# Retimed per-unit schedule of the projection, MLP and key-maxima pieces, with the transposed query input staged in the output tile

A Trainium2 kernel in raw Bass, reviewed for correctness before it was run.

## The reference

~~~python
import numpy as np
import jax
import jax.numpy as jnp
def _softmax(x, axis=-1):
    return jax.nn.softmax(x, axis=axis)
def _gelu(x):
    return jax.nn.gelu(x, approximate=True)
def _silu(x):
    return jax.nn.silu(x)
def _sigmoid(x):
    return jax.nn.sigmoid(x)
def _layernorm(x, axis=-1, eps=1e-05):
    m = jnp.mean(x, axis=axis, keepdims=True)
    v = jnp.var(x, axis=axis, keepdims=True)
    return (x - m) / jnp.sqrt(v + eps)
def _scatter_add(tgt, idx, src, axis=0):
    return tgt.at[idx].add(src)
def _segment_sum(src, seg, n):
    return jax.ops.segment_sum(src, seg, n)
kernel_name = 'mk_xattn_seq_d2_seqx_r8_60ec42'
def setup_inputs(seed: int=0):
    np.random.seed(seed)
    _w = jnp.asarray
    def _rec_inputs():
        import jax
        import jax.numpy as jnp
        _rk = jax.random.key(seed)
        x = -0.0003929 + 0.9999 * jax.random.normal(jax.random.fold_in(_rk, 1), (8, 256, 256), jnp.float32)
        _lenS = 256 - jax.random.randint(jax.random.fold_in(_rk, 7), (8,), 0, max(1, 256 // 4) + 1, jnp.int32)
        _lenS2 = 1601 - jax.random.randint(jax.random.fold_in(_rk, 8), (8,), 0, max(1, 1601 // 4) + 1, jnp.int32)
        _ctx_2048P = jax.random.normal(jax.random.fold_in(_rk, 11), (8, 16, 256), jnp.float32)
        _ctx_2048c = jax.random.dirichlet(jax.random.fold_in(_rk, 511), 0.3 * jnp.ones((16,), jnp.float32), (8, 1601))
        _ctx_2048t = jnp.einsum('bsk,bkd->bsd', _ctx_2048c, _ctx_2048P)
        _ctx_2048t = _ctx_2048t * jax.lax.rsqrt(jnp.mean(jnp.square(_ctx_2048t)) + 1e-12) * 0.953939
        ctx_2048 = -8.57375e-05 + 0.999917 * (_ctx_2048t + 0.3 * jax.random.normal(jax.random.fold_in(_rk, 611), (8, 1601, 256), jnp.float32))
        _validS = jnp.arange(256)[None, :] < _lenS[:, None]
        _validS2 = jnp.arange(1601)[None, :] < _lenS2[:, None]
        _causal = jnp.tril(jnp.ones((256, 256), dtype=bool))
        mask_BxS2_bf1 = jnp.ones((8, 1601), dtype=bool)
        return (x, ctx_2048, mask_BxS2_bf1)
    x, ctx_2048, mask_BxS2_bf1 = _rec_inputs()
    def _L0_xattn_setup():
        import jax, jax.numpy as jnp
        import numpy as np
        HIDDEN = 256
        HEADS = 16
        HEAD_DIM = HIDDEN // HEADS
        LN_EPS = 1e-05
        GATE_INIT = 0.5
        def _layer_norm(x, gamma, beta):
            mu = jnp.mean(x, axis=-1, keepdims=True)
            var = jnp.mean(jnp.square(x - mu), axis=-1, keepdims=True)
            return (x - mu) * jax.lax.rsqrt(var + LN_EPS) * gamma + beta
        key = jax.random.key(seed)
        ks = jax.random.split(key, 8)
        B, T_TEXT, T_AUDIO = (4, 256, 1500)
        s = 0.02
        return {'hidden_states': jax.random.normal(ks[0], (B, T_TEXT, HIDDEN), jnp.float32), 'audio_kv': jax.random.normal(ks[1], (B, T_AUDIO, HIDDEN), jnp.float32), 'audio_attention_mask': jnp.ones((B, T_AUDIO), dtype=bool), 'Wq': jax.random.normal(ks[2], (HIDDEN, HIDDEN), jnp.float32) * s, 'Wk': jax.random.normal(ks[3], (HIDDEN, HIDDEN), jnp.float32) * s, 'Wv': jax.random.normal(ks[4], (HIDDEN, HIDDEN), jnp.float32) * s, 'Wo': jax.random.normal(ks[5], (HIDDEN, HIDDEN), jnp.float32) * s, 'ln_gamma': jnp.ones((HIDDEN,), jnp.float32), 'ln_beta': jnp.zeros((HIDDEN,), jnp.float32), 'gate': jnp.array([GATE_INIT], jnp.float32)}
    _L0_xattn_all = _L0_xattn_setup()
    _L0_xattn_in = {k: v for k, v in _L0_xattn_all.items() if k in ('Wq', 'Wk', 'Wv', 'Wo', 'ln_gamma', 'ln_beta', 'gate')}
    del _L0_xattn_all
    def _L1_xattn_setup():
        import jax, jax.numpy as jnp
        import numpy as np
        D = 256
        H = 16
        HD = D // H
        INNER = 4 * D
        EPS = 1e-05
        def layer_norm(x, w, b):
            mu = jnp.mean(x, axis=-1, keepdims=True)
            var = jnp.mean(jnp.square(x - mu), axis=-1, keepdims=True)
            return (x - mu) * jax.lax.rsqrt(var + EPS) * w + b
        key = jax.random.key(seed)
        ks = jax.random.split(key, 12)
        B, LQ, LK = (4, 128, 256)
        std = 0.02
        inp = {'hidden_states': jax.random.normal(ks[0], (B, LQ, D), jnp.float32), 'encoder_hidden_states': jax.random.normal(ks[1], (B, LK, D), jnp.float32), 'encoder_attention_mask': jnp.ones((B, LK), dtype=bool), 'ln1_w': jnp.ones((D,), jnp.float32), 'ln1_b': jnp.zeros((D,), jnp.float32), 'q_w': jax.random.normal(ks[2], (D, D), jnp.float32) * std, 'q_b': jnp.zeros((D,), jnp.float32), 'k_w': jax.random.normal(ks[3], (D, D), jnp.float32) * std, 'k_b': jnp.zeros((D,), jnp.float32), 'v_w': jax.random.normal(ks[4], (D, D), jnp.float32) * std, 'v_b': jnp.zeros((D,), jnp.float32), 'cproj_w': jax.random.normal(ks[5], (D, D), jnp.float32) * std, 'cproj_b': jnp.zeros((D,), jnp.float32), 'ln2_w': jnp.ones((D,), jnp.float32), 'ln2_b': jnp.zeros((D,), jnp.float32), 'fc_w': jax.random.normal(ks[6], (D, INNER), jnp.float32) * std, 'fc_b': jnp.zeros((INNER,), jnp.float32), 'proj_w': jax.random.normal(ks[7], (INNER, D), jnp.float32) * std, 'proj_b': jnp.zeros((D,), jnp.float32)}
        return inp
    _L1_xattn_all = _L1_xattn_setup()
    _L1_xattn_in = {k: v for k, v in _L1_xattn_all.items() if k in ('ln1_w', 'ln1_b', 'q_w', 'q_b', 'k_w', 'k_b', 'v_w', 'v_b', 'cproj_w', 'cproj_b', 'ln2_w', 'ln2_b', 'fc_w', 'fc_b', 'proj_w', 'proj_b')}
    del _L1_xattn_all
    return {'x': x, 'ctx_2048': ctx_2048, 'mask_BxS2_bf1': mask_BxS2_bf1, 'L0_xattn_Wq': _L0_xattn_in['Wq'], 'L0_xattn_Wk': _L0_xattn_in['Wk'], 'L0_xattn_Wv': _L0_xattn_in['Wv'], 'L0_xattn_Wo': _L0_xattn_in['Wo'], 'L0_xattn_ln_gamma': _L0_xattn_in['ln_gamma'], 'L0_xattn_ln_beta': _L0_xattn_in['ln_beta'], 'L0_xattn_gate': _L0_xattn_in['gate'], 'L1_xattn_ln1_w': _L1_xattn_in['ln1_w'], 'L1_xattn_ln1_b': _L1_xattn_in['ln1_b'], 'L1_xattn_q_w': _L1_xattn_in['q_w'], 'L1_xattn_q_b': _L1_xattn_in['q_b'], 'L1_xattn_k_w': _L1_xattn_in['k_w'], 'L1_xattn_k_b': _L1_xattn_in['k_b'], 'L1_xattn_v_w': _L1_xattn_in['v_w'], 'L1_xattn_v_b': _L1_xattn_in['v_b'], 'L1_xattn_cproj_w': _L1_xattn_in['cproj_w'], 'L1_xattn_cproj_b': _L1_xattn_in['cproj_b'], 'L1_xattn_ln2_w': _L1_xattn_in['ln2_w'], 'L1_xattn_ln2_b': _L1_xattn_in['ln2_b'], 'L1_xattn_fc_w': _L1_xattn_in['fc_w'], 'L1_xattn_fc_b': _L1_xattn_in['fc_b'], 'L1_xattn_proj_w': _L1_xattn_in['proj_w'], 'L1_xattn_proj_b': _L1_xattn_in['proj_b']}
def reference(x, ctx_2048, mask_BxS2_bf1, L0_xattn_Wq, L0_xattn_Wk, L0_xattn_Wv, L0_xattn_Wo, L0_xattn_ln_gamma, L0_xattn_ln_beta, L0_xattn_gate, L1_xattn_ln1_w, L1_xattn_ln1_b, L1_xattn_q_w, L1_xattn_q_b, L1_xattn_k_w, L1_xattn_k_b, L1_xattn_v_w, L1_xattn_v_b, L1_xattn_cproj_w, L1_xattn_cproj_b, L1_xattn_ln2_w, L1_xattn_ln2_b, L1_xattn_fc_w, L1_xattn_fc_b, L1_xattn_proj_w, L1_xattn_proj_b):
    import jax
    import jax.numpy as jnp
    def _L0_xattn_ref(hidden_states, audio_kv, audio_attention_mask, Wq, Wk, Wv, Wo, ln_gamma, ln_beta, gate):
        import jax, jax.numpy as jnp
        import numpy as np
        HIDDEN = 256
        HEADS = 16
        HEAD_DIM = HIDDEN // HEADS
        LN_EPS = 1e-05
        GATE_INIT = 0.5
        def _layer_norm(x, gamma, beta):
            mu = jnp.mean(x, axis=-1, keepdims=True)
            var = jnp.mean(jnp.square(x - mu), axis=-1, keepdims=True)
            return (x - mu) * jax.lax.rsqrt(var + LN_EPS) * gamma + beta
        B, Tt, D = hidden_states.shape
        Ta = audio_kv.shape[1]
        scale = HEAD_DIM ** (-0.5)
        a = _layer_norm(audio_kv, ln_gamma, ln_beta)
        Q = (hidden_states @ Wq.T).reshape(B, Tt, HEADS, HEAD_DIM).transpose(0, 2, 1, 3)
        K = (a @ Wk.T).reshape(B, Ta, HEADS, HEAD_DIM).transpose(0, 2, 1, 3)
        V = (a @ Wv.T).reshape(B, Ta, HEADS, HEAD_DIM).transpose(0, 2, 1, 3)
        scores = jnp.einsum('bhtd,bhsd->bhts', Q, K) * scale
        mask = audio_attention_mask[:, None, None, :]
        scores = jnp.where(mask, scores, jnp.float32(-jnp.inf))
        attn = jax.nn.softmax(scores, axis=-1)
        out = jnp.einsum('bhts,bhsd->bhtd', attn, V)
        out = out.transpose(0, 2, 1, 3).reshape(B, Tt, D)
        out = out @ Wo.T
        return hidden_states + jnp.tanh(gate) * out
    def _L1_xattn_ref(hidden_states, encoder_hidden_states, encoder_attention_mask, ln1_w, ln1_b, q_w, q_b, k_w, k_b, v_w, v_b, cproj_w, cproj_b, ln2_w, ln2_b, fc_w, fc_b, proj_w, proj_b):
        import jax, jax.numpy as jnp
        import numpy as np
        D = 256
        H = 16
        HD = D // H
        INNER = 4 * D
        EPS = 1e-05
        def layer_norm(x, w, b):
            mu = jnp.mean(x, axis=-1, keepdims=True)
            var = jnp.mean(jnp.square(x - mu), axis=-1, keepdims=True)
            return (x - mu) * jax.lax.rsqrt(var + EPS) * w + b
        B, LQ, _ = hidden_states.shape
        LK = encoder_hidden_states.shape[1]
        residual = hidden_states
        x = layer_norm(hidden_states, ln1_w, ln1_b)
        q = (x @ q_w + q_b).reshape(B, LQ, H, HD).transpose(0, 2, 1, 3)
        k = (encoder_hidden_states @ k_w + k_b).reshape(B, LK, H, HD).transpose(0, 2, 1, 3)
        v = (encoder_hidden_states @ v_w + v_b).reshape(B, LK, H, HD).transpose(0, 2, 1, 3)
        scale = 1.0 / np.sqrt(HD).astype(np.float32)
        scores = jnp.einsum('bhqd,bhkd->bhqk', q, k) * scale
        mask = encoder_attention_mask[:, None, None, :]
        mask_value = jnp.finfo(scores.dtype).min
        scores = jnp.where(mask, scores, mask_value)
        attn = jax.nn.softmax(scores, axis=-1)
        out = jnp.einsum('bhqk,bhkd->bhqd', attn, v)
        out = out.transpose(0, 2, 1, 3).reshape(B, LQ, D)
        out = out @ cproj_w + cproj_b
        hidden = out + residual
        residual = hidden
        y = layer_norm(hidden, ln2_w, ln2_b)
        y = jax.nn.gelu(y @ fc_w + fc_b, approximate=True)
        y = y @ proj_w + proj_b
        return residual + y
    x = _L0_xattn_ref(x, ctx_2048, mask_BxS2_bf1, L0_xattn_Wq, L0_xattn_Wk, L0_xattn_Wv, L0_xattn_Wo, L0_xattn_ln_gamma, L0_xattn_ln_beta, L0_xattn_gate)
    x = _L1_xattn_ref(x, ctx_2048, mask_BxS2_bf1, L1_xattn_ln1_w, L1_xattn_ln1_b, L1_xattn_q_w, L1_xattn_q_b, L1_xattn_k_w, L1_xattn_k_b, L1_xattn_v_w, L1_xattn_v_b, L1_xattn_cproj_w, L1_xattn_cproj_b, L1_xattn_ln2_w, L1_xattn_ln2_b, L1_xattn_fc_w, L1_xattn_fc_b, L1_xattn_proj_w, L1_xattn_proj_b)
    return x
_drawn_inputs = setup_inputs
def setup_inputs(seed=0):
    import zlib
    import numpy as np
    out = dict(_drawn_inputs(seed))
    spreads = {'L0_xattn_ln_gamma': (1.0, 0.6),
     'L0_xattn_ln_beta': (0.0, 0.8),
     'L1_xattn_ln1_w': (1.0, 0.6),
     'L1_xattn_ln1_b': (0.0, 0.8),
     'L1_xattn_q_b': (0.0, 0.8),
     'L1_xattn_k_b': (0.0, 0.8),
     'L1_xattn_v_b': (0.0, 0.267),
     'L1_xattn_cproj_b': (0.0, 0.1),
     'L1_xattn_ln2_w': (1.0, 0.6),
     'L1_xattn_ln2_b': (0.0, 0.8),
     'L1_xattn_fc_b': (0.0, 0.1),
     'L1_xattn_proj_b': (0.0, 0.1)}
    factors = {'L0_xattn_Wq': 8.0, 'L0_xattn_Wk': 8.0, 'L1_xattn_q_w': 8.0, 'L1_xattn_k_w': 8.0}
    for name, (base, spread) in spreads.items():
        noise = np.random.default_rng([zlib.crc32(name.encode()), seed]).standard_normal(out[name].shape)
        drawn = base * np.exp(spread * noise) if base else spread * noise
        out[name] = jnp.asarray(drawn.astype(out[name].dtype))
    for name, factor in factors.items():
        out[name] = (out[name] * factor).astype(out[name].dtype)
    return out
~~~

## The kernel before

This version passed the check below.

Parts that the change does not touch are left out, as marked.

~~~python
from contextlib import ExitStack
import concourse.bass as bass
from concourse import mybir
F32 = mybir.dt.float32
BF16 = mybir.dt.bfloat16
ALU = mybir.AluOpType
ACT = mybir.ActivationFunctionType
AX = mybir.AxisListType
P = 128
B, T, S, D, H, DH, FF = 8, 256, 1601, 256, 16, 16, 1024
NT = -(-S // P)
LAST = S - (NT - 1) * P
FULL = (NT - 1) * P
CH = D // P
TT = T // P
HG = 4
NG = H // HG
VW = DH + 1
FT = FF // P
PARTS = ((0, 0), (0, 1), (1, 0), (1, 1), (0, 2), (2, 0))
RP = len(PARTS) * DH
RA = RP + 1
RB = RA + 3
CW = 401
CS = 400
LN_EPS = 1e-5
MASKED = -3.0e38
GELU_A, GELU_B = 0.7978845608028654, 0.044715
UNITS = NG * NT
LOOPS = 6
EARLY = 5
CHUNKS_AT = ([[(1, 5)], [(1, 6)], [(1, 7)], [(1, 8)], [(1, 9), (1, 10)], [(1, 11), (1, 12)], [(1, 13), (1, 14)],
              [(1, 15)]] + [[(2, c)] for c in range(EARLY)])
MAXIMA_AT = {9: ("MX", 1), 22: ("MX", 2), 35: ("MX", 3), 48: ("MX", 4)}
VALUES_AT = {33: ("V", 0), 36: ("V", 1), 38: ("V", 2), 42: ("V", 3), 45: ("V", 4), 49: ("V", 5), 51: ("V", 6)}
PREP0_FIRST_AT = {10: ("T", 0), 11: ("T", 1), 12: ("T", 2), 13: ("T", 3), 14: ("T", 4), 15: ("T", 5), 16: ("T", 6),
                  17: ("K", 0, 0), 18: ("K", 0, 1), 19: ("K", 0, 2), 20: ("K", 0, 3), 21: ("XT",), 23: ("Q",),
                  24: ("K", 1, 0), 25: ("K", 1, 1), 28: ("K", 1, 2), 30: ("K", 1, 3)} | VALUES_AT
PREP0_AT = {2: ("T", 0), 4: ("T", 1), 6: ("T", 2), 7: ("T", 3), 8: ("T", 4), 10: ("T", 5), 11: ("T", 6),
            12: ("K", 0, 0), 14: ("K", 0, 1), 16: ("K", 0, 2), 18: ("K", 0, 3), 19: ("XT",), 20: ("Q",),
            23: ("K", 1, 0), 25: ("K", 1, 1), 28: ("K", 1, 2), 30: ("K", 1, 3)} | VALUES_AT
PREP1_AT = {1: ("T", 0), 2: ("T", 1), 4: ("T", 2), 6: ("T", 3), 7: ("T", 4), 11: ("T", 5), 12: ("T", 6),
            14: ("K", 0, 0), 15: ("K", 0, 1), 17: ("K", 0, 2), 18: ("K", 0, 3), 20: ("XT",), 21: ("Q",),
            23: ("K", 1, 0), 25: ("K", 1, 1), 28: ("K", 1, 2), 30: ("K", 1, 3)} | VALUES_AT
POST0_AT = {3: ("WO", 0), 5: ("WO", 1)}
POST1_AT = {3: ("WO", 0), 5: ("WO", 1), 8: ("HT",), 10: ("FC", 0), 13: ("FC", 1), 16: ("FC", 2), 19: ("FC", 3),
            24: ("PJ", 0), 27: ("PJ", 1)}
FETCHES = ((slice(0, 8), 2), (slice(8, 12), 3), (slice(12, 16), 4))
class Block:
    def __init__(self, n0, i, prep, prep_b, post, post_b):
        self.n0, self.i, self.par = n0, i, n0 % 2
        self.n = n0 + 2 * i
        self.prep, self.prep_b, self.post, self.post_b = prep, prep_b, post, post_b
        self.attends = 0 <= n0 < 16
        at = {}
        if self.attends:
            at.update({u: m for u, m in MAXIMA_AT.items() if n0 < 15 or m[1] < NG})
        for more in ({None: {}, 0: PREP0_AT if n0 == 2 else PREP0_FIRST_AT, 1: PREP1_AT}[prep], {None: {}, 0: POST0_AT, 1: POST1_AT}[post]):
            assert not set(at) & set(more)
            at.update(more)
        if n0 < 0:
            at[100] = ("MX", NG)
        self.pieces = [at[u] for u in sorted(at)]
        self.at = {u: at[u] for u in sorted(at)}
        self.misc0 = 0
    def misc(self, piece):
        return self.misc0 + self.pieces.index(piece)
    def group(self, g):
        return 4 * self.n + g
    def split(self, o):
        return 9 * (self.n + 1) + o
    def split_ever(self, o):
        return self.n0 >= 0 or o >= 2
    def split_buffer(self, o):
        return (9 * (self.n0 + 1) + o) % 2
    def split_uses(self, o):
        return 9 * self.i + (9 * (self.n0 + 1) + o) // 2
    def uses_through(self, o, buf):
        s = 9 * (self.n0 + 1) + o
        last = s if s % 2 == buf else s - 1
        return 9 * self.i + last // 2 + 1
ORDER = {-1: (0, 0, None, 0), 0: (0, 1, None, 0), 1: (1, 0, 0, 0), 2: (0, 2, 0, 1), 3: (1, 1, 1, 0),
         14: (1, 7, 0, 7), 15: (None, 0, 1, 6), 16: (None, 0, 1, 7)}
def make_block(n0, i):
    prep, pb, post, qb = ORDER[n0]
    at_zero = {n: Block(n, 0, *ORDER[n]) for n in ORDER}
    count = {n: len(b.pieces) for n, b in at_zero.items()}
    blk = Block(n0, i, prep, pb + i, post, qb + i)
    per_loop = count[2] + count[3]
    if n0 <= 3:
        blk.misc0 = sum(count[n] for n in range(-1, n0)) + per_loop * i
    else:
        blk.misc0 = sum(count[n] for n in range(-1, 2)) + per_loop * LOOPS + sum(count[n] for n in range(14, n0))
    return blk
def walk(engine, visit):
    for n0 in (-1, 0, 1):
        visit(make_block(n0, 0))
    with engine.Fori(0, LOOPS) as i:
        for n0 in (2, 3):
            visit(make_block(n0, i))
# ... lines 101 to 106 left out
def unit_chunks(blk, u):
    if not blk.attends:
        return []
    through = NG + 2 if blk.n0 < 15 else NG
    return [(u // NT + ahead, c) for ahead, c in CHUNKS_AT[u % NT] if u // NT + ahead < through]
FIRST_CHUNKS = [(NG, c) for c in range(16)] + [(NG + 1, c) for c in range(EARLY)]
def tile_rows(j):
    return P if j < NT - 1 else LAST
def build(nc, x, ctx, mask, Wq0, Wk0, Wv0, Wo0, gamma0, beta0, gate, ln1_w, ln1_b, q_w, q_b, k_w, k_b, v_w, v_b,
          o_w, o_b, ln2_w, ln2_b, fc_w, fc_b, pj_w, pj_b, out):
    scr_k = nc.dram_tensor("scr_k", [CH, 3, P, S], BF16, kind="Internal").ap()
    scr_q = nc.dram_tensor("scr_q", [3, CH, P, T], BF16, kind="Internal").ap()
    scr_max = nc.dram_tensor("scr_max", [2, 3 * HG * TT, P], BF16, kind="Internal").ap()
    scr_mask = nc.dram_tensor("scr_mask", [B, S], BF16, kind="Internal").ap()
    scr_vb = nc.dram_tensor("scr_vb", [D], F32, kind="Internal").ap()
    scr_row = nc.dram_tensor("scr_row", [2, D], F32, kind="Internal").ap()
    es = ExitStack()
    with es:
        def sb(name, shape, dt=F32):
            return es.enter_context(nc.sbuf_tensor(name, shape, dt))
        def sem(name):
            return es.enter_context(nc.semaphore(name))
# ... lines 129 to 164 left out
        normed = sb("normed", [P, TT, D])
        x_t = sb("x_t", [P, CH, T])
        hid = sb("hid", [P, TT, D])
        z = sb("z", [P, 2, T])
# ... lines 169 to 179 left out
        p_sc = es.enter_context(nc.psum_tensor("p_sc", [P, 2, 512], F32))
        p_mx = es.enter_context(nc.psum_tensor("p_mx", [P, 2, 2, 512], F32))
        p_acc = es.enter_context(nc.psum_tensor("p_acc", [P, 512], F32))
        p_misc = es.enter_context(nc.psum_tensor("p_misc", [P, 512], F32))
# ... lines 184 to 212 left out
        misc_ready = sem("misc_ready")
        misc_saved = sem("misc_saved")
        high_ready = sem("high_ready")
        mid_ready = sem("mid_ready")
# ... lines 217 to 243 left out
        N_RAW, N_LOAD = 3 + 2 * 16, 15 + 8 + 4
        LOADED, RAW_LOADED = 16 * N_LOAD, 16 * N_RAW
# ... lines 246 to 257 left out
        STATS_AT = 36
# ... lines 259 to 267 left out
        def _(sp):
# ... lines 269 to 333 left out
            def maxima_move(blk, g):
                G = blk.group(g)
                slot = g % 2
                hold(sp, misc_saved, blk.misc(("MX", g)) + 1)
                if blk.n0 > 0 or (blk.n0 == 0 and g >= 2):
                    hold(sp, max_in, 16 * (G - 1))
# ... lines 340 to 344 left out
            def visit(blk):
# ... lines 346 to 349 left out
                if blk.n0 == 0:
                    sp.dma_start(xin[1][:, :, :], x[1].rearrange("(p t) d -> p t d", t=TT)).then_inc(x_in, 16)
                units = range(UNITS) if blk.attends else [u for u in blk.at]
                for u in units:
                    piece = blk.at.get(u)
# ... lines 355 to 357 left out
                    if piece == ("T", NT // 2) and blk.n0 < 14:
                        ctx_load(sp, next_ctx(blk), blk.misc(piece) + 1)
                    if piece == ("WO", 1) and blk.post == 0 and blk.prep == 0:
                        hold(sp, misc_saved, blk.misc(piece) + 1)
                        sp.dma_start(xin[1][:, :, :], x[blk.prep_b].rearrange("(p t) d -> p t d", t=TT)
                                     ).then_inc(x_in, 16)
                    if kind == "MX":
                        if blk.post == 1 and piece[1] == (NG if blk.n0 < 15 else NG - 1):
                            hold(sp, y_out, 16 * (blk.post_b + 1))
                        maxima_move(blk, piece[1])
                    if piece == ("PJ", 1):
                        hold(sp, misc_saved, blk.misc(piece) + 1)
                        sp.dma_start(out[blk.post_b].rearrange("(p t) d -> p t d", t=TT), y[:, :, :]
                                     ).then_inc(y_out, 16)
                    if blk.prep is not None and (u == 26 if blk.attends else piece == ("Q",)):
                        fetch_stacks(n + 1, blk, 0, blk.prep_b, blk.n0 < 0)
                    if blk.prep is not None and (u == 40 if blk.attends else piece == ("K", 1, 3)):
                        fetch_stacks(n + 1, blk, 1, blk.prep_b, blk.n0 < 0)
            walk(sp, visit)
# ... lines 377 to 380 left out
        def _(pool):
# ... lines 382 to 411 left out
            def visit(blk):
                units = range(UNITS) if blk.attends else [-1] + [u for u in blk.at]
                for u in units:
                    piece = blk.at.get(u)
                    if blk.prep == 0 and blk.n0 < 2 and u == (7 if blk.attends else -1):
                        inverse_root(mv[:, :, 1], rstd[:, :], blk.prep_b, ctx_var, ctx_eps, ctx_rstd)
                    if blk.n0 in (1, 3) and u == STATS_AT + 8:
# ... lines 419 to 421 left out
                    if blk.prep == 1 and u == 11:
                        pool.tensor_copy(kept_at(blk, blk.prep)[:, :, :], x1[:, :, :]).then_inc(kept, 1)
                    if blk.post == 1 and piece == ("WO", 1):
                        inverse_root(mv2[:, :, 1], rstd2[:, :], blk.post_b, ln_var[1], ln_eps[1], ln_rstd[1])
                        pool.wait_ge(ln_done[1], blk.post_b + 1)
# ... lines 427 to 432 left out
        def gelu_steps(blk, u, after):
            units = list(range(UNITS)) if blk.attends else list(blk.at)
            back = units.index(u) - ((1, 2, 3) if blk.attends else (0, 1, 1))[after]
            piece = blk.at.get(units[back]) if back >= 0 and blk.post == 1 else None
            return [piece[1]] if piece and piece[0] == "FC" else []
        @block.scalar
        def _(act):
# ... lines 440 to 442 left out
            act.dma_start(wpj[:, :, :], pj_w.rearrange("(f i) o -> i f o", i=P)).then_inc(loaded, 16)
            act.dma_start(mask_u, mask).then_inc(loaded, 16)
            act.wait_ge(const_made, 8)
            with nc.allow_non_contiguous_dma(reason="a bias spread over the heads' rows, once"):
                for q in range(HG):
                    act.dma_start(wo[1][32 * q:32 * q + DH, :, :],
                                  o_w.rearrange("(g q d) e -> q d g e", q=HG, d=DH)[q]).then_inc(loaded, 16)
                    act.dma_start(vb_pad[1][32 * q:32 * q + DH, :],
                                  v_b.rearrange("(g q d) -> q d g", q=HG, d=DH)[q]).then_inc(loaded, 16)
            act.dma_start(pj_bias[:, :], pj_b.unsqueeze(0).broadcast_to([P, D])).then_inc(loaded, 16)
            act.dma_start(tgate, gate.unsqueeze(0).broadcast_to([P, 1])).then_inc(loaded, 16)
            act.dma_start(y[0:1, 0, :], o_b.unsqueeze(0)).then_inc(loaded, 16)
            act.dma_start(y[0:1, 1, :], o_b.unsqueeze(0)).then_inc(loaded, 16)
            act.wait_ge(loaded, LOADED)
            act.activation(tgate, tgate, ACT.Tanh).then_inc(gate_ready, 1)
            def save_piece(blk, piece):
                kind, m = piece[0], blk.misc(piece)
                act.wait_ge(misc_ready, m + 1)
                if kind == "T":
                    k = piece[1]
                    if k < NT // 2:
                        act.activation(ctxt[:, 2 * k:2 * k + 2, :, :].rearrange("p j c s -> p (j c s)"),
                                       p_misc[:, :], ACT.Copy).then_inc(misc_saved, 1)
                    else:
                        act.activation(ctxt[:, NT - 1, :, 0:LAST],
                                       p_misc[:, 0:2 * P].rearrange("p (c s) -> p c s", c=CH)[:, :, 0:LAST],
                                       ACT.Copy).then_inc(misc_saved, 1)
                elif kind == "K":
                    o, w = split_no(piece), chunk_cols(piece[2])
                    buf = blk.split_buffer(o)
                    if blk.split_ever(o):
                        act.wait_ge(parts_out[buf], 16 * blk.split_uses(o))
                    act.activation(parts[buf][:, 0, 0:w], p_misc[:, 0:w], ACT.Identity,
                                   bias=kbias[blk.prep][:, piece[1]:piece[1] + 1]).then_inc(high_ready, 1)
                elif kind == "Q":
                    buf = blk.split_buffer(4)
                    act.wait_ge(parts_out[buf], 16 * blk.split_uses(4))
                    for c in range(CH):
                        ins = act.activation(parts[buf][:, 0, T * c:T * c + T], p_misc[:, T * c:T * c + T],
                                             ACT.Identity, bias=qbias[blk.prep][:, c:c + 1])
                    ins.then_inc(high_ready, 1)
                elif kind == "V":
                    k = piece[1]
                    dst = vals[1 - blk.par]
                    if k == 0 and blk.n0 >= 1:
                        act.wait_ge(weighed, UNITS * blk.n)
                    rows = tile_rows(2 * k)
                    js = slice(2 * k, min(2 * k + 2, NT))
                    nj = js.stop - js.start
                    act.activation(dst[0:rows, js, :, 0:DH],
                                   p_misc[0:rows, 0:D * nj].rearrange("p (j h d) -> p j h d", j=nj, h=H),
                                   ACT.Copy).then_inc(misc_saved, 1)
                elif kind in ("XT", "HT"):
                    act.activation(x_t[:, :, :].rearrange("p c t -> p (c t)"), p_misc[:, :], ACT.Copy
                                   ).then_inc(misc_saved, 1)
                elif kind == "FC":
                    k, b = piece[1], blk.post_b
                    if k:
                        act.wait_ge(gelu_ready, 4 * b + k)
                    for a in range(2):
                        f = 2 * k + a
                        ins = act.activation(z[:, a, :], p_misc[:, T * a:T * a + T], ACT.Identity,
                                             bias=fcbias[:, f:f + 1])
                    ins.then_inc(misc_saved, 1)
                    act.wait_ge(misc_saved, m + 1)
                    act.activation(z2[:, :, :], z[:, :, :], ACT.Square).then_inc(square_ready, 1)
            def tanh(blk, k):
                act.wait_ge(cube_ready, 4 * blk.post_b + k + 1)
                act.activation(z2[:, :, :], z2[:, :, :], ACT.Tanh, scale=GELU_A * GELU_B).then_inc(tanh_ready, 1)
            def exps(blk, u):
                j, rows = u % NT, tile_rows(u % NT)
                for half in range(2):
                    k = 104 * blk.n + 2 * u + half
                    act.wait_ge(scores_ready, k + 1)
                    if half == 0 and (blk.n0 > 0 or u >= 2):
                        act.wait_ge(weighed, UNITS * blk.n + u - 1)
                    act.activation(prob[0:rows, u % 2, 2 * half:2 * half + 2, :].rearrange("p h t -> p (h t)"),
                                   p_sc[0:rows, half, :], ACT.Exp).then_inc(exp_done, 1)
            def save_sums(G, through):
                act.wait_ge(weighed, through)
                if not isinstance(G, int) or G:
                    act.wait_ge(o_ready, G)
                act.activation(o_raw[:, :], p_acc[:, 0:T], ACT.Copy).then_inc(acc_saved, 1)
            def visit(blk):
                units = range(UNITS) if blk.attends else list(blk.at)
                for u in (units if blk.attends else [0, *units]):
                    if blk.attends:
                        exps(blk, u)
                    if u % NT == 0 and (blk.attends and (blk.n0 > 0 or u) or (blk.n0 == 16 and u == 0)):
                        g = u // NT
                        save_sums(blk.group(g) - 1, UNITS * blk.n + u)
                    piece = blk.at.get(u)
                    for k in gelu_steps(blk, u, 1) if u in units else []:
                        tanh(blk, k)
                    if piece and piece[0] not in ("MX", "WO", "PJ"):
                        save_piece(blk, piece)
            for k, w in enumerate((wq[0], wk[0], wv[0])):
                act.wait_ge(w_turned, k + 1)
                act.activation(w[:, :, :].rearrange("p c o -> p (c o)"), p_sc[:, k % 2, :], ACT.Copy
                               ).then_inc(w_saved, 1)
            for k in range(2):
                act.wait_ge(w_turned, 4 + k)
                act.activation(wo[0][:, 2 * k:2 * k + 2, :].rearrange("p g e -> p (g e)"), p_mx[:, 0, k, :], ACT.Copy
                               ).then_inc(w_saved, 1)
            walk(act, visit)
        @block.vector
        def _(dve):
            dve.memset(p_acc[:, :], 0.0).then_inc(dve_step, 1)
# ... lines 551 to 641 left out
            def do_piece(blk, piece):
                kind, m = piece[0], blk.misc(piece)
                if kind == "MX":
                    dve.wait_ge(misc_ready, m + 1)
                    if blk.n0 >= 0:
                        dve.wait_ge(max_out, 16 * blk.group(piece[1]))
                    dve.tensor_copy(max_rows[:, :], p_misc[0:24, 0:P // 2].bitcast(BF16)).then_inc(misc_saved, 1)
                elif kind in ("K", "Q"):
                    o = split_no(piece)
# ... lines 651 to 656 left out
                    if kind == "K":
                        dve.scalar_tensor_tensor(out=rest[:, buf, 0:w], in0=p_misc[:, 0:w], scalar=bias,
                                                 in1=parts[buf][:, 0, 0:w], op0=ALU.add, op1=ALU.subtract
                                                 ).then_inc(misc_saved, 1)
                    else:
                        for c in range(CH):
                            cs = slice(T * c, T * c + T)
                            ins = dve.scalar_tensor_tensor(out=rest[:, buf, cs], in0=p_misc[:, cs],
                                                           scalar=qbias[blk.prep][:, c:c + 1],
                                                           in1=parts[buf][:, 0, cs], op0=ALU.add, op1=ALU.subtract)
                        ins.then_inc(misc_saved, 1)
                    dve.wait_ge(misc_saved, m + 1)
                    dve.tensor_copy(parts[buf][:, 1, 0:w], rest[:, buf, 0:w]).then_inc(mid_ready, 1)
                elif kind == "WO":
                    t, b = piece[1], blk.post_b
                    dve.wait_ge(misc_ready, m + 1)
                    if blk.post == 0:
                        if t == 0 and blk.n0 != 1:
                            dve.wait_ge(kept, b)
                        if blk.n0 == 1:
                            dve.wait_ge(gate_ready, 1)
                        dve.scalar_tensor_tensor(out=x1[:, t, :], in0=p_misc[:, 0:D], scalar=tgate,
                                                 in1=xin[1 - blk.par][:, t, :], op0=ALU.mult, op1=ALU.add
                                                 ).then_inc(misc_saved, 1)
                    else:
                        if t == 0:
                            dve.wait_ge(kept, b + 1)
                        dve.tensor_tensor(hid[:, t, :], p_misc[:, 0:D], kept_at(blk, None)[:, t, :], ALU.add
                                          ).then_inc(misc_saved, 1)
                        if t == 1:
                            dve.wait_ge(misc_saved, m + 1)
                            ln_rows(1, hid, b)
                elif kind == "PJ":
                    t, b = piece[1], blk.post_b
                    dve.wait_ge(misc_ready, m + 1)
                    if t == 0:
                        dve.wait_ge(hid_biased, b + 1)
                        if blk.n0 == 16:
                            dve.wait_ge(y_out, 16 * b)
                    dve.scalar_tensor_tensor(out=y[:, t, :], in0=p_misc[:, 0:D], scalar=0.5, in1=hid[:, t, :],
                                             op0=ALU.mult, op1=ALU.add).then_inc(misc_saved, 1)
            def cube(blk, k):
                dve.wait_ge(square_ready, 4 * blk.post_b + k + 1)
                dve.scalar_tensor_tensor(out=z2[:, :, :], in0=z2[:, :, :], scalar=1.0 / GELU_B, in1=z[:, :, :],
                                         op0=ALU.add, op1=ALU.mult).then_inc(cube_ready, 1)
            def gelu(blk, k):
                dve.wait_ge(tanh_ready, 4 * blk.post_b + k + 1)
                dve.scalar_tensor_tensor(out=g_t[:, 2 * k:2 * k + 2, :], in0=z2[:, :, :], scalar=1.0, in1=z[:, :, :],
                                         op0=ALU.add, op1=ALU.mult).then_inc(gelu_ready, 1)
            def visit(blk):
                if not blk.attends and blk.prep == 0:
                    ctx_stat_tiles(blk, range(NT), 1)
                    ctx_var_all(blk.prep_b)
                    ctx_apply(blk, range(NT))
                if blk.n0 == 16:
                    for step in range(3):
                        divide(blk.group(0) - 1, NG - 1, step)
                for u in (range(UNITS) if blk.attends else list(blk.at)):
                    piece = blk.at.get(u)
                    cs = unit_chunks(blk, u)
                    if cs:
                        reduce_chunk(blk, *cs[0])
                    if blk.n0 < 0 and piece and piece[0] == "MX":
                        for g, c in FIRST_CHUNKS:
                            reduce_chunk(blk, g, c)
                    if blk.n0 == 0:
                        if u <= 6:
                            ctx_stat_tiles(blk, range(2 * u, min(2 * u + 2, NT)), 1)
                        if u == 6:
                            ctx_var_all(blk.prep_b)
                        if 8 <= u <= 14:
                            ctx_apply(blk, range(2 * u - 16, min(2 * u - 14, NT)))
                    if blk.n0 == 2 and u <= 6:
                        ctx_apply(blk, range(2 * u, min(2 * u + 2, NT)))
                    if blk.n0 in (1, 3) and STATS_AT <= u <= STATS_AT + 6:
                        ctx_stat_tiles(blk, range(2 * (u - STATS_AT), min(2 * (u - STATS_AT) + 2, NT)), 2)
                    if blk.n0 in (1, 3) and u == STATS_AT + 7:
                        ctx_var_all(next_prep_b(blk))
                    if blk.post == 1 and (u == 6 if blk.attends else piece == ("HT",)):
                        ln_apply(1, hid, blk.post_b)
                    if blk.prep == 1 and u == 10:
                        if blk.post == 1:
                            dve.wait_ge(ln_done[1], blk.post_b + 1)
                        else:
                            dve.wait_ge(misc_saved, blk.misc(("WO", 1)) + 1)
                        ln_rows(0, x1, blk.prep_b)
                    if blk.prep == 1 and u == 13:
                        if blk.post == 1:
                            dve.wait_ge(misc_saved, blk.misc(("HT",)) + 1)
                        ln_apply(0, x1, blk.prep_b)
                    for k in gelu_steps(blk, u, 2):
                        gelu(blk, k)
                    for k in gelu_steps(blk, u, 0):
                        cube(blk, k)
                    if piece and piece[0] in ("MX", "K", "Q", "WO", "PJ"):
                        do_piece(blk, piece)
                    if len(cs) > 1:
                        reduce_chunk(blk, *cs[1])
                    if blk.attends and u % NT < 3 and (blk.n0 > 0 or u >= NT):
                        divide(blk.group(u // NT) - 1, (u // NT - 1) % NG, u % NT)
            walk(dve, visit)
        @block.tensor
        def _(pe):
            mm = nc.tensor.matmul
            pe.wait_ge(const_made, 10)
            pe.wait_ge(dve_step, 3)
            pe.wait_ge(raw_loaded, RAW_LOADED)
            for k in range(3):
                if k == 2:
                    pe.wait_ge(w_saved, 1)
                for ci in range(CH):
                    for co in range(CH):
                        ins = nc.tensor.transpose(p_sc[:, k % 2, D * ci + P * co:D * ci + P * co + P],
                                                  raw_qkv[k][:, co, P * ci:P * ci + P], ident[:, :])
                ins.then_inc(w_turned, 1)
            for k in range(2):
                for g in range(2):
                    for ce in range(CH):
                        ins = nc.tensor.transpose(
                            p_mx[:, 0, k, D * g + P * ce:D * g + P * ce + P],
                            raw_o[:, ce, 2 * k + g, :, :].rearrange("p q d -> p (q d)"), ident[:, :])
                ins.then_inc(w_turned, 1)
            pe.wait_ge(w_saved, 5)
            pe.wait_ge(loaded, LOADED)
            jobs = [(wk[0], c_b0, 0, CH), (wv[0], c_b0, 2, CH), (wq[1], c_b1, 4, CH), (wfc, c_b2, 8, FT)]
            for w, shift, col, nm in jobs:
                for m in range(nm):
                    for c in range(CH):
                        ins = mm(p_misc[:, col + m:col + m + 1], w[:, c, P * m:P * m + P], shift[:, c:c + 1],
                                 start=(c == 0), stop=(c == CH - 1))
            ins.then_inc(bias_summed, 1)
            pe.wait_ge(vb_moved, 16 * 5)
# ... lines 789 to 832 left out
                    ins = mm(p_acc[32 * q:32 * q + VW, 0:T],
                             vals[par][0:rows, j, h, :], prob[0:rows, u % 2, q, :],
                             start=(j == 0), stop=(j == NT - 1))
                ins.then_inc(weighed, 1)
            def do_piece(blk, piece):
                kind, m = piece[0], blk.misc(piece)
                if blk.n0 >= 0 or m:
                    pe.wait_ge(misc_saved, m)
                if kind == "T":
                    k = piece[1]
                    js = range(2 * k, min(2 * k + 2, NT))
                    if blk.prep == 0:
                        pe.wait_ge(ctx_normed, NT * blk.prep_b + js[-1] + 1)
                    elif k == 0:
                        pe.wait_ge(ctx_in, 32 * (blk.n + 2))
                    for j in js:
                        r = tile_rows(j)
                        for c in range(CH):
                            o = D * (j - js[0]) + P * c
                            ins = nc.tensor.transpose(p_misc[:, o:o + r], ctxn[0:r, j, P * c:P * c + P],
                                                      ident[0:r, 0:r])
                elif kind == "K":
                    mo, ck = piece[1:]
                    w = chunk_cols(ck)
                    for c in range(CH):
                        rhs = ctxt[:, 4 * ck:4 * ck + 4, c, :] if ck < 3 else ctxt[:, NT - 1, c, 0:LAST]
                        ins = mm(p_misc[:, 0:w], wk[blk.prep][:, c, P * mo:P * mo + P], rhs,
                                 start=(c == 0), stop=(c == CH - 1))
                elif kind == "V":
                    k = piece[1]
                    for j in range(2 * k, min(2 * k + 2, NT)):
                        r, o = tile_rows(j), D * (j % 2)
                        for c in range(CH):
                            ins = mm(p_misc[0:r, o:o + D], ctxt[:, j, c, 0:r], wv[blk.prep][:, c, :],
                                     start=(c == 0), stop=(c == CH - 1))
                elif kind in ("XT", "HT"):
                    if kind == "HT":
                        pe.wait_ge(ln_done[1], blk.post_b + 1)
                        src = normed
                    elif blk.prep == 1:
                        pe.wait_ge(ln_done[0], blk.prep_b + 1)
                        src = normed
                    else:
                        pe.wait_ge(x_in, 16 * (blk.prep_b + 1))
                        src = xin[1 - blk.par]
                    for c in range(CH):
                        for t in range(TT):
                            o = T * c + P * t
                            ins = nc.tensor.transpose(p_misc[:, o:o + P], src[:, t, P * c:P * c + P], ident[:, :])
                elif kind == "Q":
                    for mo in range(CH):
                        for c in range(CH):
                            ins = mm(p_misc[:, T * mo:T * mo + T], wq[blk.prep][:, c, P * mo:P * mo + P],
                                     x_t[:, c, :], start=(c == 0), stop=(c == CH - 1))
                elif kind == "WO":
                    t = piece[1]
                    pe.wait_ge(o_ready, blk.group(0))
                    pe.wait_ge(rows_placed, 32)
                    for g in range(NG):
                        ins = mm(p_misc[:, 0:D], o_t[:, g, P * t:P * t + P], wo[blk.post][:, g, :],
                                 start=(g == 0), stop=(g == NG - 1))
                elif kind == "FC":
                    for a in range(2):
                        f = 2 * piece[1] + a
                        for c in range(CH):
                            ins = mm(p_misc[:, T * a:T * a + T], wfc[:, c, P * f:P * f + P], x_t[:, c, :],
                                     start=(c == 0), stop=(c == CH - 1))
                elif kind == "PJ":
                    t = piece[1]
                    pe.wait_ge(gelu_ready, 4 * (blk.post_b + 1))
                    for f in range(FT):
                        ins = mm(p_misc[:, 0:D], g_t[:, f, P * t:P * t + P], wpj[:, f, :],
                                 start=(f == 0), stop=(f == FT - 1))
                elif kind == "MX":
                    pe.wait_ge(max_split, blk.group(piece[1]) + 1)
                    ins = nc.tensor.transpose(p_misc[0:24, 0:P // 2].bitcast(BF16),
                                              max_parts[:, :, :].rearrange("p k a -> p (k a)"), ident_h[:, :])
                ins.then_inc(misc_ready, 1)
            def weigh_last_of_before(blk):
                weigh(1 - blk.par, UNITS * blk.n - 1, 0, UNITS - 1, False)
            def visit(blk):
                for u in (range(UNITS) if blk.attends else list(blk.at)):
                    piece = blk.at.get(u)
                    cs = unit_chunks(blk, u)
                    if blk.attends:
                        scores(blk, u)
                        if cs:
                            chunk(blk, *cs[0])
                        if piece:
                            do_piece(blk, piece)
                        if u == 0:
                            if blk.n0 > 0:
                                weigh_last_of_before(blk)
                        else:
                            weigh(blk.par, UNITS * blk.n + u - 1, blk.group((u - 1) // NT), u - 1,
                                  blk.n0 == 0 and u == 1)
                        if len(cs) > 1:
                            chunk(blk, *cs[1])
                    elif blk.n0 == 16 and u == list(blk.at)[0]:
                        weigh_last_of_before(blk)
                    if blk.n0 < 0 and piece[0] == "MX":
                        for g, c in FIRST_CHUNKS:
                            chunk(blk, g, c)
                    if piece and not blk.attends:
                        do_piece(blk, piece)
            walk(pe, visit)
_INS = ['x', 'ctx_2048', 'mask_BxS2_bf1', 'L0_xattn_Wq', 'L0_xattn_Wk', 'L0_xattn_Wv', 'L0_xattn_Wo',
# ... lines 940 to 943 left out
def kernel(**inputs):
# ... lines 945 to 950 left out
    for name in _INS:
# ... lines 952 to 955 left out
        args.append(nc.dram_tensor(f"in_{name}_dram", a.shape, _mybir.dt.from_np(a.dtype), kind="ExternalInput").ap())
    args.append(nc.dram_tensor("out_0_dram", (B, T, D), F32, kind="ExternalOutput").ap())
# ... lines 958 to 961 left out
~~~

## The change

The change spreads the shared `p_misc` work more evenly over the 52 attention units of a block, so that the exponentials and score matmuls wait less on it. The MLP pieces move later and further apart, while the layer-1 query transpose moves earlier. To let the query transpose overlap the MLP, which still reads `x_t`, the `XT` piece now lands in `y`, which is idle until the `PJ` pieces fill it. The key-maximum chunks are regrouped so that double chunks fall on different units.

~~~diff
--- before.py
+++ after.py
@@ -28,24 +28,24 @@
 GELU_A, GELU_B = 0.7978845608028654, 0.044715
 UNITS = NG * NT
 LOOPS = 6
 EARLY = 5
-CHUNKS_AT = ([[(1, 5)], [(1, 6)], [(1, 7)], [(1, 8)], [(1, 9), (1, 10)], [(1, 11), (1, 12)], [(1, 13), (1, 14)],
-              [(1, 15)]] + [[(2, c)] for c in range(EARLY)])
+CHUNKS_AT = ([[(1, 5)], [(1, 6)], [(1, 7)], [(1, 8), (1, 9)], [(1, 10)], [(1, 11), (1, 12)], [(1, 13)],
+              [(1, 14), (1, 15)]] + [[(2, c)] for c in range(EARLY)])
 MAXIMA_AT = {9: ("MX", 1), 22: ("MX", 2), 35: ("MX", 3), 48: ("MX", 4)}
 VALUES_AT = {33: ("V", 0), 36: ("V", 1), 38: ("V", 2), 42: ("V", 3), 45: ("V", 4), 49: ("V", 5), 51: ("V", 6)}
 PREP0_FIRST_AT = {10: ("T", 0), 11: ("T", 1), 12: ("T", 2), 13: ("T", 3), 14: ("T", 4), 15: ("T", 5), 16: ("T", 6),
                   17: ("K", 0, 0), 18: ("K", 0, 1), 19: ("K", 0, 2), 20: ("K", 0, 3), 21: ("XT",), 23: ("Q",),
                   24: ("K", 1, 0), 25: ("K", 1, 1), 28: ("K", 1, 2), 30: ("K", 1, 3)} | VALUES_AT
-PREP0_AT = {2: ("T", 0), 4: ("T", 1), 6: ("T", 2), 7: ("T", 3), 8: ("T", 4), 10: ("T", 5), 11: ("T", 6),
+PREP0_AT = {2: ("T", 0), 3: ("T", 1), 5: ("T", 2), 7: ("T", 3), 8: ("T", 4), 10: ("T", 5), 11: ("T", 6),
             12: ("K", 0, 0), 14: ("K", 0, 1), 16: ("K", 0, 2), 18: ("K", 0, 3), 19: ("XT",), 20: ("Q",),
             23: ("K", 1, 0), 25: ("K", 1, 1), 28: ("K", 1, 2), 30: ("K", 1, 3)} | VALUES_AT
-PREP1_AT = {1: ("T", 0), 2: ("T", 1), 4: ("T", 2), 6: ("T", 3), 7: ("T", 4), 11: ("T", 5), 12: ("T", 6),
-            14: ("K", 0, 0), 15: ("K", 0, 1), 17: ("K", 0, 2), 18: ("K", 0, 3), 20: ("XT",), 21: ("Q",),
+PREP1_AT = {1: ("T", 0), 2: ("T", 1), 3: ("T", 2), 5: ("T", 3), 7: ("T", 4), 10: ("T", 5), 11: ("T", 6),
+            13: ("K", 0, 0), 14: ("XT",), 15: ("K", 0, 1), 17: ("K", 0, 2), 19: ("K", 0, 3), 20: ("Q",),
             23: ("K", 1, 0), 25: ("K", 1, 1), 28: ("K", 1, 2), 30: ("K", 1, 3)} | VALUES_AT
-POST0_AT = {3: ("WO", 0), 5: ("WO", 1)}
-POST1_AT = {3: ("WO", 0), 5: ("WO", 1), 8: ("HT",), 10: ("FC", 0), 13: ("FC", 1), 16: ("FC", 2), 19: ("FC", 3),
-            24: ("PJ", 0), 27: ("PJ", 1)}
+POST0_AT = {4: ("WO", 0), 6: ("WO", 1)}
+POST1_AT = {4: ("WO", 0), 6: ("WO", 1), 8: ("HT",), 12: ("FC", 0), 16: ("FC", 1), 26: ("FC", 2), 29: ("FC", 3),
+            34: ("PJ", 0), 41: ("PJ", 1)}
 FETCHES = ((slice(0, 8), 2), (slice(8, 12), 3), (slice(12, 16), 4))
 class Block:
     def __init__(self, n0, i, prep, prep_b, post, post_b):
         self.n0, self.i, self.par = n0, i, n0 % 2
@@ -492,10 +492,10 @@
                     act.activation(dst[0:rows, js, :, 0:DH],
                                    p_misc[0:rows, 0:D * nj].rearrange("p (j h d) -> p j h d", j=nj, h=H),
                                    ACT.Copy).then_inc(misc_saved, 1)
                 elif kind in ("XT", "HT"):
-                    act.activation(x_t[:, :, :].rearrange("p c t -> p (c t)"), p_misc[:, :], ACT.Copy
-                                   ).then_inc(misc_saved, 1)
+                    act.activation((y if kind == "XT" else x_t)[:, :, :].rearrange("p c t -> p (c t)"), p_misc[:, :],
+                                   ACT.Copy).then_inc(misc_saved, 1)
                 elif kind == "FC":
                     k, b = piece[1], blk.post_b
                     if k:
                         act.wait_ge(gelu_ready, 4 * b + k)
@@ -731,9 +731,9 @@
                     if blk.n0 in (1, 3) and STATS_AT <= u <= STATS_AT + 6:
                         ctx_stat_tiles(blk, range(2 * (u - STATS_AT), min(2 * (u - STATS_AT) + 2, NT)), 2)
                     if blk.n0 in (1, 3) and u == STATS_AT + 7:
                         ctx_var_all(next_prep_b(blk))
-                    if blk.post == 1 and (u == 6 if blk.attends else piece == ("HT",)):
+                    if blk.post == 1 and (u == 7 if blk.attends else piece == ("HT",)):
                         ln_apply(1, hid, blk.post_b)
                     if blk.prep == 1 and u == 10:
                         if blk.post == 1:
                             dve.wait_ge(ln_done[1], blk.post_b + 1)
@@ -882,9 +882,9 @@
                 elif kind == "Q":
                     for mo in range(CH):
                         for c in range(CH):
                             ins = mm(p_misc[:, T * mo:T * mo + T], wq[blk.prep][:, c, P * mo:P * mo + P],
-                                     x_t[:, c, :], start=(c == 0), stop=(c == CH - 1))
+                                     y[:, c, :], start=(c == 0), stop=(c == CH - 1))
                 elif kind == "WO":
                     t = piece[1]
                     pe.wait_ge(o_ready, blk.group(0))
                     pe.wait_ge(rows_placed, 32)
~~~

## The check

The check is the build for the chip, then a run in the instruction-level simulator with its race detector on. The run must end, and the outputs must be finite and agree with the reference within bounds. The ways it can end:

A. it passes
B. a data race: two accesses to the same memory (SBUF, PSUM or DRAM) that nothing orders, a PSUM bank conflict among them
C. a semaphore race: a wait that different increments can meet, or an increment or clear that is not ordered with a wait and can change what the wait sees
D. deadlock or hang: instructions wait on each other for ever, whether the build finds the cycle, the simulator stops, or the run times out
E. NaN or inf turns up in an output or on the way
F. wrong values: finite, but they differ from the reference by more than the check allows
G. a read of memory that was never written or still holds another tile's data, or an access out of bounds
H. the build refuses the kernel: no space, an operand or instruction that the hardware rules do not allow, or a check of the builder such as low-precision accumulation
I. the chip stops the program with an error

## The review, before the run

**Table checks.** No two pieces share a unit in any block.
- Block 3 has PREP1 at 1, 2, 3, 5, 7, 10, 11, 13, 14, 15, 17, 19, 20, 23, 25, 28, 30 plus the V units. POST1 is at 4, 6, 8, 12, 16, 26, 29, 34, 41, and MX at 9, 22, 35, 48.
- `CHUNKS_AT` still has 13 entries and covers chunks 5 to 15 once each. The last is at `u % NT == 7`, before each MX at offset 9.
- The K and Q order that `split_no` numbers is unchanged, so the `parts` counts hold.

**`x_t`.** It is now written only by `HT` (u=8) and read by FC 0 to 3 (12, 16, 26, 29). The `misc_saved`/`misc_ready` chain orders these. `XT` at 14 no longer touches it.

**`normed`.** `ln_apply(1)` runs at u=7 after WO 1 at 6, and `HT` reads at 8. `ln_apply(0)` at 13 waits for the HT save, and `XT` at 14 waits on `ln_done[0]`. This is safe.

**GELU chain.** FC 0 at 12 gives cube 13, tanh 14, gelu 15, and FC 1 at 16 waits for `gelu_ready`. FC 2 at 26 gives gelu at 29 on the vector engine. FC 3's save at 29 waits for it, and that gelu needs only the tanh of unit 28. There is no cycle. PJ 0 at 34 follows the last gelu at 32.

**`y`, within a block.** ACT writes at 14, 19 or 21, PE reads in Q at 20 or 23, and DVE writes at 34 and 41 after `misc_ready`. This is ordered.

**`y`, across blocks.** The store to `out` must finish before the next `XT`. In block 3, SP runs `hold(sp, y_out, 16 * (blk.post_b + 1))` at MX 4 (u=48) before `maxima_move`. The next block's first scores should need that move, so ACT is ordered behind it.

**`y`, at set-up.** `y[0:1, ...]` stages `o_b`, and DVE probably reads it. Block -1's `XT` now writes `y` before any `rows_placed` wait. ACT has by then waited on `parts_out` for K(0,2). If SP issues both transfers and waits for the row store, the order holds. Those lines are not shown, so some race risk remains.

**SP's order in block 15 deserves the least trust.** SP walks the units in order, and its `y_out` hold depends on where MX and PJ fall:

`if blk.post == 1 and piece[1] == (NG if blk.n0 < 15 else NG - 1): hold(sp, y_out, 16 * (blk.post_b + 1))`

Block 15 is `(None, 0, 1, 6)`, so `post_b` is 6. It has no MX 4, because of `if n0 < 15 or m[1] < NG`, so the hold sits at MX 3, which is u=35. It asks for `y_out >= 112`.

The only increments of `y_out` in view are the stores to `out` at `piece == ("PJ", 1)`. The six trips of block 3 (post_b 0 to 5) give 96. The seventh store is block 15's own.

Before the change PJ 1 was at u=27, so SP issued that store eight units ahead of the hold. Now PJ 1 is at u=41, so the same queue must pass the hold at 35 before it reaches the store that would satisfy it. SP waits for itself.

The stall then spreads. `maxima_move` for group 4*15+3 = 63 comes after the hold, so the maxima for the last group's scores, units 39 to 51, never arrive. PE should stop at unit 39, ahead of PJ 1. The hold does not depend on timing, so no ordering luck rescues it.

Block 3 escapes because its hold is at u=48, after 41. Block 16 has no MX pieces.

**Numerics.** `y` is [P, TT, D] and `x_t` is [P, CH, T], both 128 by 2 by 256 F32. The flattening and `y[:, c, :]` therefore match, and values would be unchanged.

Chances: A 4%, B 6%, C 1%, D 85%, E 1%, F 1%, G 1%, H 1%, I 0%.

Forecast: D.

## The result

The version deadlocked.

~~~text
DeadlockException: Deadlock detected!
simulate(): machine quiescent with 45 timeline(s) still parked — deadlock:
  core 0 I-1214: parked on SemWait { wait: SyncWait { sync_type: semaphore, id: 165, ant_name: Some("y_out"), wait_mode: sem_ge_imm, wait_value: Some(112), wait_reg: None }, receive_overhead_ns: 0 }
  core 0 I-13841: parked on DeviceAcquire { device: Engine { engine: PE, component: WAIT_STAGE }, role: OTHER, parts: DeviceParts { mask: 65535, mode: 0 } }
  core 0 I-13841: parked on SemWait { wait: SyncWait { sync_type: semaphore, id: 128, ant_name: Some("max_in"), wait_mode: sem_ge_imm, wait_value: Some(1024), wait_reg: None }, receive_overhead_ns: 29 }
  core 0 I-13842: parked on DeviceAcquire { device: Engine { engine: PE, component: WAIT_STAGE }, role: OTHER, parts: DeviceParts { mask: 65535, mode: 0 } }
  core 0 I-13844: parked on DeviceAcquire { device: Engine { engine: PE, component: WAIT_STAGE }, role: OTHER, parts: DeviceParts { mask: 65535, mode: 0 } }
  core 0 I-13845: parked on DeviceAcquire { device: Engine { engine: PE, component: WAIT_STAGE }, role: OTHER, parts: DeviceParts { mask: 65535, mode: 0 } }
  core 0 I-13847: parked on DeviceAcquire { device: Engine { engine: PE, component: WAIT_STAGE }, role: OTHER, parts: DeviceParts { mask: 65535, mode: 0 } }
  core 0 I-13848: parked on DeviceAcquire { device: Engine { engine: PE, component: WAIT_STAGE }, role: OTHER, parts: DeviceParts { mask: 65535, mode: 0 } }
  core 0 I-13849: parked on DeviceAcquire { device: Engine { engine: PE, component: WAIT_STAGE }, role: OTHER, parts: DeviceParts { mask: 65535, mode: 0 } }
  core 0 I-13850: parked on DeviceAcquire { device: Engine { engine: PE, component: WAIT_STAGE }, role: OTHER, parts: DeviceParts { mask: 65535, mode: 0 } }
  core 0 I-14060: parked on DeviceAcquire { device: Engine { engine: Pool, component: WAIT_STAGE }, role: OTHER, parts: DeviceParts { mask: 65535, mode: 0 } }
  core 0 I-1461: parked on SemWait { wait: SyncWait { sync_type: semaphore, id: 152, ant_name: Some("ln_var1"), wait_mode: sem_ge_imm, wait_value: Some(8), wait_reg: None }, receive_overhead_ns: 35 }
  core 0 I-1463: parked on DeviceAcquire { device: Engine { engine: Pool, component: 
~~~

## The repair

A later version passed the same check. Against the failing version:

~~~diff
--- before.py
+++ after.py
@@ -356,19 +356,19 @@
                     if kind in ("K", "Q"):
                         split_out(blk, piece)
                     if piece == ("T", NT // 2) and blk.n0 < 14:
                         ctx_load(sp, next_ctx(blk), blk.misc(piece) + 1)
                     if piece == ("WO", 1) and blk.post == 0 and blk.prep == 0:
                         hold(sp, misc_saved, blk.misc(piece) + 1)
                         sp.dma_start(xin[1][:, :, :], x[blk.prep_b].rearrange("(p t) d -> p t d", t=TT)
                                      ).then_inc(x_in, 16)
                     if kind == "MX":
-                        if blk.post == 1 and piece[1] == (NG if blk.n0 < 15 else NG - 1):
+                        if blk.post == 1 and piece[1] == NG:
                             hold(sp, y_out, 16 * (blk.post_b + 1))
                         maxima_move(blk, piece[1])
                     if piece == ("PJ", 1):
                         hold(sp, misc_saved, blk.misc(piece) + 1)
                         sp.dma_start(out[blk.post_b].rearrange("(p t) d -> p t d", t=TT), y[:, :, :]
                                      ).then_inc(y_out, 16)
                     if blk.prep is not None and (u == 26 if blk.attends else piece == ("Q",)):
                         fetch_stacks(n + 1, blk, 0, blk.prep_b, blk.n0 < 0)
                     if blk.prep is not None and (u == 40 if blk.attends else piece == ("K", 1, 3)):
~~~

## Why

**The fault.** It is a wait in the SP queue that stands ahead of the only DMA able to satisfy it. The line itself was not edited; the schedule moved around it:

`if blk.post == 1 and piece[1] == (NG if blk.n0 < 15 else NG - 1):`
`hold(sp, y_out, 16 * (blk.post_b + 1))`

Block 15 is `15: (None, 0, 1, 6)`, so `post` is 1 and `post_b` is 6. Its `MX` 4 is dropped by `if n0 < 15 or m[1] < NG`, so the hold falls on `MX` 3. `MAXIMA_AT` puts `MX` 3 at unit 35. The wait value is 16 * 7 = 112, the value in the tool's first parked line. That line names no engine. DVE has a wait for the same value, but in block 16, behind a `misc_ready` that PE, parked in block 15, had not given.

**What can raise `y_out`.** The increments in view are the stores to `out` at `piece == ("PJ", 1)`. Block 3 runs in six trips with `post_b` 0 to 5, which gives 96. The seventh store belongs to block 15.

**The order in SP.** SP walks `range(UNITS)` in order.
- Before the change `PJ` 1 was at unit 27, so the store was issued before the hold at 35.
- After it, `POST1_AT` has `41: ("PJ", 1)`. In code order the hold at 35 comes first, then `maxima_move(blk, 3)`, then the store at 41.

SP therefore waits at 35 for an increment from a DMA it would issue only at 41.

**The rest of the message.** The withheld move is for group 4 * 15 + 3 = 63, the 64th move. PE is parked on `max_in` at 1024 = 16 * 64. PE's `PJ` 1 at unit 41 comes later in PE's code than the scores of unit 39, the first unit of that group. So the result in `y` could not be finished either.

`ln_var1` at 8 fits the layer-norm step of block 16, where `post_b` is 7 and `inverse_root` runs after its `WO` 1. It is downstream of the stall. The `DeviceAcquire` lines shown are on PE and Pool, and read as instructions queued at or behind the parked waits.

**The repair.** It changes one condition to `piece[1] == NG`.
- Block 15 has no `MX` 4, so its hold disappears. SP goes on to the move at 35 and the store at 41.
- Block 3 already used `NG`, at unit 48, after `PJ` 1 at 41. Its behaviour is unchanged.

This is a cure. In the code shown, the next writer of `y` after block 15's store is `PJ` 0 of block 16, since neither block has a `prep` and so neither has an `XT`. DVE already waits there: `if blk.n0 == 16:` then `dve.wait_ge(y_out, 16 * b)`, with b = 7, again 112. The removed hold duplicated that order. The repaired version passed with the race detector on.

**What has nothing to do with it.** The repair leaves the new `CHUNKS_AT`, the prep tables, the `XT` staging in `y` and the shifted `ln_apply` as they were. Of the change, the position of `PJ` 1 after `MX` 3 is what closes the wait.

**What is not settled.** The tool's list is cut off, and the lines that hold PE's `max_in` wait and the increment in `maxima_move` are left out. Those parts are read from the numbers. Putting `PJ` 0 and then `PJ` 1 at free units before 35, with `PJ` 0 no earlier than the last gelu at 32, should also end the stall; not run with the rest of this schedule.

## On a chip

It would very likely hang on a chip too, since the SP instruction stream would stop at a semaphore wait whose last needed increment, in the code shown, comes from a later DMA in that same stream. This rests on the code's order and on the Trainium skill's "Debugging Trainium Hangs" page, which gives unsatisfiable semaphore waits as a usual cause of kernel hangs; no chip run is shown.

## The review in hindsight

The review named the fault and the letter. The deciding step was to evaluate the conditional hold for each block that has `post == 1`, and to set the resulting unit against the new place of the store: "the same queue must pass the hold at 35 before it reaches the store that would satisfy it."

The 112 it worked out for the hold is the value in the tool's `y_out` line; the message does not show the count reached, which the review put at 96. Its prediction for group 63 matches `max_in` at 1024.

One thing it left out is that block 16's own `dve.wait_ge(y_out, 16 * b)` already orders the next write of `y`, which makes block 15's hold unnecessary. That did not affect the forecast, but it points straight at the repair.

The race it kept open at set-up, over `o_b` staged in `y`, did not show: the repaired version keeps that staging and passed with the race detector on.

## What to carry to other kernels

When a schedule table is retimed, list for each queue the waits and the DMAs that satisfy them in the new program order, and check that no wait now precedes its own producer in the same queue. Do this for every block variant, above all the last ones, where a missing piece moves a conditional wait to another unit. Before keeping or dropping such a wait, ask which later access it protects and whether the engine that makes that access already waits, ahead of it, for a value that covers the same store. A wait elsewhere that does not order that access does not replace it.
